# A change to a kernel

A Trainium2 kernel in raw Bass. Each change is traced through the code before it is run; then its result is given, and at the end why.

## The inputs

The reference program's inputs, by name, type and shape:

~~~text
r_bottom_output: float32 [512, 128]
ids: int32 [512, 26]
tbl_0: float32 [125000, 128]
tbl_1: float32 [12500, 128]
tbl_2: float32 [1250, 128]
tbl_3: float32 [1000, 128]
tbl_4: float32 [1000, 128]
tbl_5: float32 [1000, 128]
tbl_6: float32 [12500, 128]
tbl_7: float32 [1000, 128]
tbl_8: float32 [1000, 128]
tbl_9: float32 [1250, 128]
tbl_10: float32 [1000, 128]
tbl_11: float32 [12500, 128]
tbl_12: float32 [1250, 128]
tbl_13: float32 [1250, 128]
tbl_14: float32 [12500, 128]
tbl_15: float32 [12500, 128]
tbl_16: float32 [1250, 128]
tbl_17: float32 [1250, 128]
tbl_18: float32 [12500, 128]
tbl_19: float32 [12500, 128]
tbl_20: float32 [1000, 128]
tbl_21: float32 [1250, 128]
tbl_22: float32 [12500, 128]
tbl_23: float32 [1250, 128]
tbl_24: float32 [1000, 128]
tbl_25: float32 [1000, 128]
W_top1: float32 [479, 512]
b_top1: float32 [512]
W_top2: float32 [512, 256]
b_top2: float32 [256]
W_top3: float32 [256, 1]
~~~

## The kernel

This version passes the check below.

~~~python
import concourse.bass as bass
from concourse import mybir
from contextlib import ExitStack
B = 512
D = 128
TABLES = 26
FEATURES = TABLES + 1
TILES = B // 128
LAST = TILES - 1
GROUPS = 32
BANK_GROUPS = GROUPS // 2
ROWS = COLS = FEATURES - 1
KTILES = 4
FIRST = FEATURES - 4 * KTILES
MOVES = [
    (range(6, 10), 0, 9, 0, 23),
    (range(2, 6), 0, 5, 1, 26),
    (range(1, 11, 9), 0, 6, 2, 26),
    (range(10, 11), 6, 10, 3, 26)]
BIAS_QUADRANT, BIAS_ROW = 3, 31
H1_AFTER, L2_AFTER = 2, 4
N1, N2 = 512, 256
K2 = N1 // 128
LOOKED_UP = [3, 4, 5, 7, 8, 10, 20, 24, 25]
LOOKED = len(LOOKED_UP)
VOCAB = 1000
VP = 125
VK = VOCAB // VP
FIRST_CHUNKS = 2
RING = 3
HOT_RING = 14
CHUNKS = KTILES + 1 + 2
CHUNK_RING = 2 * RING
SLOT_TABLE = [None] + LOOKED_UP + [f for f in range(TABLES) if f not in LOOKED_UP]
def dve_tiles(i):
    return VK - 1 - i % 2
def act_tiles_before(i):
    return i * VK - sum(dve_tiles(j) for j in range(i))
def gathered_slots(k):
    return [g for g in range(FIRST + 4 * k, FIRST + 4 * k + 4) if g > LOOKED]
BANKS = [k for k in range(-2, KTILES) if gathered_slots(k)]
def tower(nc, bottom, ids, hot_ids, tables, w1, w2, b2, w3, out):
    fp32, fp32r, i32 = mybir.dt.float32, mybir.dt.float32r, mybir.dt.int32
    ALU, ACT = mybir.AluOpType, mybir.ActivationFunctionType
    ctx = ExitStack()
    with ctx:
        def sb(name, shape, dt=fp32):
            return ctx.enter_context(nc.sbuf_tensor(name, shape, dt))
        def pb(name, shape):
            return ctx.enter_context(nc.psum_tensor(name, shape, fp32))
        def sem(name):
            return ctx.enter_context(nc.semaphore(name))
        idx = sb("idx", [128, TILES * TABLES], i32)
        hot = sb("hot", [VP, RING, B], i32)
        row0 = sb("row0", [VP, 1], i32)
        row0f = sb("row0f", [VP, 1])
        minus_k = sb("minus_k", [VP, 2])
        tab = sb("tab", [128, RING, VK, D])
        tab_hi = sb("tab_hi", [VP, 2, VK, D], fp32r)
        tab_lo = sb("tab_lo", [VP, 2, VK, D], fp32r)
        square = sb("square", [VP, B])
        onehot = sb("onehot", [VP, HOT_RING, B], fp32r)
        bot = sb("bot", [128, TILES, D])
        emb = sb("emb", [128, 2, TABLES - LOOKED, D])
        embT = sb("embT", [128, TILES, 128, FEATURES])
        bot_hi = sb("bot_hi", [128, TILES, 128], fp32r)
        bot_lo = sb("bot_lo", [128, TILES, 128], fp32r)
        prod = sb("prod", [128, KTILES, 128])
        stage = sb("stage", [FIRST - 1, FIRST - 1, 128])
        prod_hi = sb("prod_hi", [128, KTILES, 128], fp32r)
        prod_lo = sb("prod_lo", [128, KTILES, 128], fp32r)
        w_hi = sb("w_hi", [128, CHUNKS, N1], fp32r)
        w_lo = sb("w_lo", [128, CHUNKS, N1], fp32r)
        b2s = sb("b2s", [1, N2])
        w3s = sb("w3s", [128, N2])
        ones = sb("ones", [128, 128])
        ident = sb("ident", [128, 128])
        h1 = sb("h1", [128, N1])
        h1T_hi = sb("h1T_hi", [128, K2, 128], fp32r)
        h1T_lo = sb("h1T_lo", [128, K2, 128], fp32r)
        h2w = sb("h2w", [128, N2])
        y = sb("y", [128, TILES])
        pT = [pb(f"pT{i}", [128, 512]) for i in range(2)]
        pG = [pb(f"pG{i}", [128, 2, 512]) for i in range(2)]
        pH1 = pb("pH1", [128, N1])
        pH2 = pb("pH2", [128, N2])
        s_ids = sem("s_ids")
        s_hotids = [sem(f"s_hotids{i}") for i in range(LOOKED)]
        s_tab = [sem(f"s_tab{i}") for i in range(LOOKED)]
        s_bot = sem("s_bot")
        s_w = [sem(f"s_w{c}") for c in range(CHUNKS)]
        s_small = sem("s_small")
        s_ident0 = sem("s_ident0")
        s_ident = sem("s_ident")
        s_row0 = sem("s_row0")
        s_row0f = sem("s_row0f")
        s_rel = sem("s_rel")
        s_ones = sem("s_ones")
        s_prod1 = sem("s_prod1")
        s_row = [[sem(f"s_row{t}_{k}") for k in BANKS] for t in range(TILES)]
        s_tabhi = sem("s_tabhi")
        s_tablo = sem("s_tablo")
        s_hotv = sem("s_hotv")
        s_sq = sem("s_sq")
        s_hota = sem("s_hota")
        s_look = sem("s_look")
        s_lookc = sem("s_lookc")
        s_bank = sem("s_bank")
        s_bankv = sem("s_bankv")
        s_banka = sem("s_banka")
        s_bothi = sem("s_bothi")
        s_botlo = sem("s_botlo")
        s_whi = sem("s_whi")
        s_wlo = sem("s_wlo")
        s_gram = sem("s_gram")
        s_gv = sem("s_gv")
        s_ga = sem("s_ga")
        s_stv = sem("s_stv")
        s_sta = sem("s_sta")
        s_moved = sem("s_moved")
        s_phi = sem("s_phi")
        s_plo = sem("s_plo")
        s_l1 = sem("s_l1")
        s_h1 = sem("s_h1")
        s_h1p = sem("s_h1p")
        s_h1hi = sem("s_h1hi")
        s_h1lo = sem("s_h1lo")
        s_l2 = sem("s_l2")
        s_y = sem("s_y")
        s_out = sem("s_out")
        block = ctx.enter_context(nc.Block())
        w1_hi, w1_lo = w_hi[:, 0:KTILES + 1, :], w_lo[:, 0:KTILES + 1, :]
        w2_hi, w2_lo = (w[:, KTILES + 1:, :].rearrange("p c (k n) -> p (c k) n", n=N2) for w in (w_hi, w_lo))
        def bank_slots(t, i):
            slots = gathered_slots(BANKS[i])
            return embT[:, t, :, slots[0]:slots[-1] + 1].rearrange("d p f -> d f p")
        def bank(t, i):
            return pT[(t * len(BANKS) + i) % 2][:, 0:128 * len(gathered_slots(BANKS[i]))].rearrange(
                "d (f p) -> d f p", p=128)
        def hot_rows(i, k):
            return onehot[:, (i * VK + k) % HOT_RING, :]
        def wait_hot_free(engine, i, k):
            if i * VK + k >= HOT_RING:
                engine.wait_ge(s_look, i * VK + k - HOT_RING + 1)
        def chunk(c):
            table = (LOOKED + (c % CHUNK_RING) // 2) % RING
            return tab[:, table, VK // 2 * (c % 2):VK // 2 * (c % 2 + 1), :].rearrange("p k d -> p (k d)")
        def even(t, i):
            return (t * len(BANKS) + i) % 2 == 0
        def gram_blocks(t):
            return pG[t % 2][:, :, 0:BANK_GROUPS * COLS].rearrange("p b (i c) -> p b i c", c=COLS)
        def copy_first(copy, blocks, quadrants):
            n = FIRST - 1
            for s in quadrants:
                last = copy(stage[:, :, s::4].rearrange("p k (b i) -> p b i k", b=2),
                            blocks[32 * s:32 * s + n, :, :, 0:n])
            return last
        def copy_columns(copy, blocks, quadrants):
            for s in quadrants:
                for j in range(4):
                    rows = FEATURES - 4 + j
                    last = copy(prod[32 * j:32 * j + rows, :, s::4].rearrange("p k (b i) -> p b i k", b=2),
                                blocks[32 * s:32 * s + rows, :, :, FIRST - 1 + j::4])
            return last
        @block.sync
        def _(sp):
            def load_lookup(i):
                if i >= RING:
                    sp.wait_ge(s_look, (i - RING + 1) * VK)
                sp.dma_start(hot[:, i % RING, :], hot_ids[i:i + 1, :].broadcast_to([VP, B])).then_inc(s_hotids[i], 16)
                sp.dma_start(tab[0:VP, i % RING, :, :], tables[LOOKED_UP[i]].rearrange(
                    "(p k) d -> p k d", k=VK)).then_inc(s_tab[i], 16)
            def load_weights(c):
                if c < CHUNK_RING:
                    sp.wait_ge(s_look, (LOOKED - RING + c // 2 + 1) * VK)
                else:
                    sp.wait_ge(s_wlo, c - CHUNK_RING + 1)
                if c <= KTILES:
                    dst, src = chunk(c), w1[:, c, :]
                else:
                    dst = chunk(c).rearrange("p (k n) -> p k n", n=N2)
                    src = w2.rearrange("(k p) n -> p k n", p=128)[:, 2 * (c - KTILES - 1):2 * (c - KTILES), :]
                sp.dma_start(dst, src).then_inc(s_w[c], 16)
            sp.dma_start(idx[:, :], ids.rearrange("(p t) f -> p (t f)", t=TILES)).then_inc(s_ids, 16)
            sp.dma_start(tab[0:VP, 0, :, :], tables[LOOKED_UP[0]].rearrange(
                "(p k) d -> p k d", k=VK)).then_inc(s_tab[0], 16)
            sp.dma_start(bot[:, :, :], bottom.rearrange("(p t) d -> p t d", t=TILES)).then_inc(s_bot, 16)
            load_lookup(1)
            load_lookup(2)
            sp.dma_start(b2s[:, :], b2.unsqueeze(0)).then_inc(s_small, 16)
            sp.dma_start(w3s[:, :], w3.rearrange("n o -> o n").broadcast_to([128, N2])).then_inc(s_small, 16)
            for i in range(RING, LOOKED):
                load_lookup(i)
            for c in range(CHUNKS):
                load_weights(c)
            for t in range(TILES):
                sp.wait_ge(s_stv, t + 1)
                sp.wait_ge(s_sta, t + 1)
                if t > 0:
                    sp.wait_ge(s_phi, t)
                    sp.wait_ge(s_plo, t)
                for columns, f0, f1, j, row in MOVES:
                    sp.dma_start(prod[32 * j + row:32 * j + row + f1 - f0, 0:len(columns), :],
                                 stage[f0:f1, columns[0] - 1:columns[-1]:columns.step, :]).then_inc(s_moved, 16)
            sp.wait_ge(s_y, TILES)
            sp.dma_start(out.rearrange("(p t) o -> p (t o)", t=TILES), y[:, :]).then_inc(s_out, 16)
            sp.wait_ge(s_out, 16)
        @block.gpsimd
        def _(pool):
            nc.gpsimd.iota(row0[:, :], [[0, 1]], base=0, channel_multiplier=VK).then_inc(s_row0, 1)
            nc.gpsimd.memset(ident[:, :], 0.0).then_inc(s_ident0, 1)
            pool.wait_ge(s_ident0, 1)
            nc.gpsimd.affine_select(out=ident[:, :], in_=ident[:, :], compare_op=ALU.not_equal, fill=1.0,
                                    base=0, pattern=[[-1, 128]], channel_multiplier=1).then_inc(s_ident, 1)
            pool.wait_ge(s_ids, 16)
            for t in range(TILES):
                for i, k in enumerate(BANKS):
                    if t >= 2:
                        pool.wait_ge(s_bank, 1 + (t - 2) * len(BANKS) + i + 1)
                    for g in gathered_slots(k):
                        f = SLOT_TABLE[g]
                        c = t * TABLES + f
                        nc.gpsimd.indirect_dma_start(
                            out=emb[:, t % 2, g - LOOKED - 1, :], out_offset=None, in_=tables[f],
                            in_offset=bass.IndirectOffsetOnAxis(ap=idx[:, c:c + 1], axis=0),
                        ).then_inc(s_row[t][i], 16)
        @block.vector
        def _(dve):
            def copy_bank(t, i):
                if even(t, i):
                    dve.wait_ge(s_bank, 1 + t * len(BANKS) + i + 1)
                    nc.vector.tensor_copy(bank_slots(t, i), bank(t, i)).then_inc(s_bankv, 1)
            def subtract(lo, whole, hi):
                return nc.vector.tensor_tensor(lo, whole, hi, ALU.subtract)
            def low_products(t):
                if t > 0:
                    dve.wait_ge(s_l1, t)
                dve.wait_ge(s_gv, t + 1)
                dve.wait_ge(s_phi, t + 1)
                subtract(prod_lo[:, :, :], prod[:, :, :], prod_hi[:, :, :]).then_inc(s_plo, 1)
            def copy_gram(t):
                dve.wait_ge(s_gram, t + 1)
                if t == 0:
                    dve.wait_ge(s_prod1, 1)
                else:
                    dve.wait_ge(s_phi, t)
                    dve.wait_ge(s_plo, t)
                    dve.wait_ge(s_moved, 16 * len(MOVES) * t)
                copy_first(nc.vector.tensor_copy, gram_blocks(t), (0, 1)).then_inc(s_stv, 1)
                copy_columns(nc.vector.tensor_copy, gram_blocks(t), (0, 1)).then_inc(s_gv, 1)
            def low_weights(c0, c1):
                for c in range(c0, c1):
                    dve.wait_ge(s_whi, c + 1)
                    subtract(w_lo[:, c, :], chunk(c), w_hi[:, c, :]).then_inc(s_wlo, 1)
            def split_h1(t):
                dve.wait_ge(s_h1p, t + 1)
                if t > 0:
                    dve.wait_ge(s_l2, t)
                whole = pG[t % 2][:, 0, :].rearrange("p (k b) -> p k b", b=128)
                nc.vector.tensor_copy(h1T_hi[:, :, :], whole).then_inc(s_h1hi, 1)
                dve.wait_ge(s_h1hi, t + 1)
                subtract(h1T_lo[:, :, :], whole, h1T_hi[:, :, :]).then_inc(s_h1lo, 1)
            def layer3(t):
                dve.wait_ge(s_l2, t + 1)
                if t == 0:
                    dve.wait_ge(s_small, 32)
                else:
                    dve.wait_ge(s_y, t)
                nc.vector.scalar_tensor_tensor(out=h2w[:, :], in0=pH2[:, :], scalar=0.0, in1=w3s[:, :],
                                               op0=ALU.max, op1=ALU.mult, accum_out=y[:, t:t + 1]).then_inc(s_y, 1)
            for m in range(2):
                nc.vector.memset(minus_k[:, m:m + 1], -float(VK - 2 + m))
            nc.vector.memset(ones[:, :], 1.0).then_inc(s_ones, 1)
            dve.wait_ge(s_row0, 1)
            nc.vector.tensor_copy(row0f[:, :], row0[:, :]).then_inc(s_row0f, 1)
            dve.wait_ge(s_row0f, 1)
            for i in range(LOOKED):
                dve.wait_ge(s_hotids[i], 16)
                nc.vector.tensor_scalar(hot[:, i % RING, :], hot[:, i % RING, :], row0f[:, :], None,
                                        ALU.subtract).then_inc(s_rel, 1)
                dve.wait_ge(s_rel, i + 1)
                for k in range(dve_tiles(i)):
                    wait_hot_free(dve, i, k)
                    nc.vector.tensor_scalar(hot_rows(i, k), hot[:, i % RING, :], float(k), None,
                                            ALU.is_equal).then_inc(s_hotv, 1)
                dve.wait_ge(s_tabhi, i + 1)
                if i >= 2:
                    dve.wait_ge(s_look, (i - 1) * VK)
                subtract(tab_lo[:, i % 2, :, :], tab[0:VP, i % RING, :, :], tab_hi[:, i % 2, :, :]).then_inc(s_tablo, 1)
                if 2 <= i < 2 + len(BANKS):
                    copy_bank(0, i - 2)
            low_weights(0, FIRST_CHUNKS)
            for i in range(LOOKED - 2, len(BANKS)):
                copy_bank(0, i)
            dve.wait_ge(s_bothi, 1)
            subtract(bot_lo[:, :, :], embT[:, :, :, 0], bot_hi[:, :, :]).then_inc(s_botlo, 1)
            low_weights(FIRST_CHUNKS, KTILES + 1)
            for i in range(0, len(BANKS)):
                copy_bank(1, i)
            for t in range(TILES):
                copy_gram(t)
                if t > 0:
                    for i in range(len(BANKS)):
                        if i == H1_AFTER:
                            split_h1(t - 1)
                        if t < LAST:
                            copy_bank(t + 1, i)
                else:
                    low_weights(KTILES + 1, CHUNKS)
                low_products(t)
                if t > 0:
                    layer3(t - 1)
            split_h1(LAST)
            layer3(LAST)
        @block.scalar
        def _(act):
            def copy_bank(t, i):
                if not even(t, i):
                    act.wait_ge(s_bank, 1 + t * len(BANKS) + i + 1)
                    nc.scalar.copy(bank_slots(t, i), bank(t, i)).then_inc(s_banka, 1)
            def start_lookup(i):
                act.wait_ge(s_tab[i], 16)
                if i >= 2:
                    act.wait_ge(s_look, (i - 1) * VK)
                nc.scalar.copy(tab_hi[:, i % 2, :, :], tab[0:VP, i % RING, :, :]).then_inc(s_tabhi, 1)
                act.wait_ge(s_rel, i + 1)
                for k in range(dve_tiles(i), VK):
                    n = act_tiles_before(i) + k - dve_tiles(i)
                    if n > 0:
                        act.wait_ge(s_hota, n)
                    nc.scalar.activation(square[:, :], hot[:, i % RING, :], ACT.Square,
                                         bias=minus_k[:, k - VK + 2:k - VK + 3]).then_inc(s_sq, 1)
                    act.wait_ge(s_sq, n + 1)
                    wait_hot_free(act, i, k)
                    nc.scalar.activation(hot_rows(i, k), square[:, :], ACT.Relu,
                                         bias=ones[0:VP, 0:1], scale=-1.0).then_inc(s_hota, 1)
            def high_weights(c0, c1):
                for c in range(c0, c1):
                    act.wait_ge(s_w[c], 16)
                    nc.scalar.copy(w_hi[:, c, :], chunk(c)).then_inc(s_whi, 1)
            def high_products(t):
                if t > 0:
                    act.wait_ge(s_l1, t)
                act.wait_ge(s_gv, t + 1)
                act.wait_ge(s_ga, t + 1)
                act.wait_ge(s_moved, 16 * len(MOVES) * (t + 1))
                nc.scalar.copy(prod_hi[:, :, :], prod[:, :, :]).then_inc(s_phi, 1)
            def copy_gram(t):
                act.wait_ge(s_gram, t + 1)
                if t == 0:
                    act.wait_ge(s_prod1, 1)
                else:
                    act.wait_ge(s_phi, t)
                    act.wait_ge(s_plo, t)
                    act.wait_ge(s_moved, 16 * len(MOVES) * t)
                copy_first(nc.scalar.copy, gram_blocks(t), (2, 3)).then_inc(s_sta, 1)
                copy_columns(nc.scalar.copy, gram_blocks(t), (2, 3)).then_inc(s_ga, 1)
            def relu(t):
                act.wait_ge(s_l1, t + 1)
                if t > 0:
                    act.wait_ge(s_h1p, t)
                nc.scalar.activation(h1[:, :], pH1[:, :], ACT.Relu).then_inc(s_h1, 1)
            act.dma_start(hot[:, 0, :], hot_ids[0:1, :].broadcast_to([VP, B])).then_inc(s_hotids[0], 16)
            act.wait_ge(s_ones, 1)
            nc.scalar.copy(prod[:, :, :], ones[:, :].unsqueeze(1).broadcast_to([128, KTILES, 128])).then_inc(s_prod1, 1)
            start_lookup(0)
            for i in range(LOOKED):
                if i + 1 < LOOKED:
                    start_lookup(i + 1)
                else:
                    high_weights(0, FIRST_CHUNKS)
                if i == 0:
                    act.wait_ge(s_bank, 1)
                    nc.scalar.copy(embT[:, :, :, 0], pT[1][:, :].rearrange("d (t p) -> d t p", p=128)).then_inc(s_banka, 1)
                act.wait_ge(s_look, (i + 1) * VK)
                nc.scalar.copy(embT[:, :, :, 1 + i], pG[i % 2][:, 0, :].rearrange(
                    "d (t p) -> d t p", p=128)).then_inc(s_lookc, 1)
                if 0 < i <= len(BANKS):
                    copy_bank(0, i - 1)
            act.wait_ge(s_banka, 1)
            nc.scalar.copy(bot_hi[:, :, :], embT[:, :, :, 0]).then_inc(s_bothi, 1)
            high_weights(FIRST_CHUNKS, KTILES + 1)
            for i in range(0, len(BANKS)):
                copy_bank(1, i)
            for t in range(TILES):
                copy_gram(t)
                if t > 0:
                    relu(t - 1)
                    if t < LAST:
                        for i in range(len(BANKS)):
                            copy_bank(t + 1, i)
                else:
                    high_weights(KTILES + 1, CHUNKS)
                high_products(t)
            relu(LAST)
        @block.tensor
        def _(pe):
            def transpose_bank(t, i):
                slots = gathered_slots(BANKS[i])
                pe.wait_ge(s_row[t][i], 16 * len(slots))
                n = (t * len(BANKS) + i) // 2
                if not even(t, i):
                    pe.wait_ge(s_banka, 1 + n)
                elif n > 0:
                    pe.wait_ge(s_bankv, n)
                for m, g in enumerate(slots):
                    last = nc.tensor.transpose(bank(t, i)[:, m, :], emb[:, t % 2, g - LOOKED - 1, :], ident[:, :])
                last.then_inc(s_bank, 1)
            def banks_copied(t, n):
                total = t * len(BANKS) + n
                pe.wait_ge(s_bankv, (total + 1) // 2)
                pe.wait_ge(s_banka, 1 + total // 2)
            def gram(t, groups):
                for i in groups:
                    for s in range(4):
                        p = 4 * i + s
                        last = nc.tensor.matmul(
                            gram_blocks(t)[32 * s:32 * s + ROWS, i // BANK_GROUPS, i % BANK_GROUPS, :],
                            embT[:, t, p, 0:ROWS], embT[:, t, p, 1:FEATURES], start=True, stop=True)
                    if i == GROUPS - 1:
                        last.then_inc(s_gram, 1)
            def terms(psum, a_hi, a_lo, b_hi, b_lo, start, stop, lo_ready):
                K = a_lo.shape[1]
                for k in range(K):
                    nc.tensor.matmul(psum, a_hi[:, k, :], b_hi[:, k, :], start=start and k == 0, stop=False)
                    nc.tensor.matmul(psum, a_hi[:, k, :], b_lo[:, k, :], start=False, stop=False)
                lo_ready()
                for k in range(K):
                    last = nc.tensor.matmul(psum, a_lo[:, k, :], b_hi[:, k, :], start=False, stop=stop and k == K - 1)
                return last
            def layer1(t):
                if t == 0:
                    pe.wait_ge(s_wlo, KTILES + 1)
                    pe.wait_ge(s_bothi, 1)
                else:
                    pe.wait_ge(s_h1, t)
                terms(pH1[:, :], bot_hi[:, t:t + 1, :], bot_lo[:, t:t + 1, :], w1_hi[:, KTILES:, :],
                      w1_lo[:, KTILES:, :], True, False, lambda: pe.wait_ge(s_botlo, 1))
                pe.wait_ge(s_phi, t + 1)
                terms(pH1[:, :], prod_hi, prod_lo, w1_hi, w1_lo, False, True,
                      lambda: pe.wait_ge(s_plo, t + 1)).then_inc(s_l1, 1)
            def transpose_h1(t):
                pe.wait_ge(s_h1, t + 1)
                for n in range(K2):
                    last = nc.tensor.transpose(pG[t % 2][:, 0, 128 * n:128 * (n + 1)],
                                               h1[:, 128 * n:128 * (n + 1)], ident[:, :])
                last.then_inc(s_h1p, 1)
            def layer2(t):
                if t == 0:
                    pe.wait_ge(s_wlo, CHUNKS)
                    pe.wait_ge(s_small, 32)
                    pe.wait_ge(s_ones, 1)
                else:
                    pe.wait_ge(s_y, t)
                nc.tensor.matmul(pH2[:, :], ones[0:1, :], b2s[:, :], start=True, stop=False)
                pe.wait_ge(s_h1hi, t + 1)
                terms(pH2[:, :], h1T_hi, h1T_lo, w2_hi, w2_lo, False, True,
                      lambda: pe.wait_ge(s_h1lo, t + 1)).then_inc(s_l2, 1)
            for i in range(LOOKED):
                if i >= 2:
                    pe.wait_ge(s_lookc, i - 1)
                pe.wait_ge(s_tabhi, i + 1)
                for k in range(VK):
                    if k < dve_tiles(i):
                        pe.wait_ge(s_hotv, i * VK - act_tiles_before(i) + k + 1)
                    else:
                        pe.wait_ge(s_hota, act_tiles_before(i) + k - dve_tiles(i) + 1)
                    nc.tensor.matmul(pG[i % 2][:, 0, :], tab_hi[:, i % 2, k, :], hot_rows(i, k),
                                     start=(k == 0), stop=False)
                pe.wait_ge(s_tablo, i + 1)
                for k in range(VK):
                    nc.tensor.matmul(pG[i % 2][:, 0, :], tab_lo[:, i % 2, k, :], hot_rows(i, k),
                                     start=False, stop=(k == VK - 1)).then_inc(s_look, 1)
                if i == 0:
                    pe.wait_ge(s_ident, 1)
                    pe.wait_ge(s_bot, 16)
                    for t in range(TILES):
                        last = nc.tensor.transpose(pT[1][:, 128 * t:128 * (t + 1)], bot[:, t, :], ident[:, :])
                    last.then_inc(s_bank, 1)
                elif i <= len(BANKS):
                    transpose_bank(0, i - 1)
            pe.wait_ge(s_lookc, LOOKED)
            for t in range(TILES):
                banks_copied(t, len(BANKS))
                if t == 0:
                    share = -(-GROUPS // len(BANKS))
                    for i in range(len(BANKS)):
                        gram(0, range(share * i, min(share * (i + 1), GROUPS)))
                        transpose_bank(1, i)
                else:
                    gram(t, range(GROUPS))
                    layer1(t - 1)
                    for i in range(len(BANKS)):
                        if i == H1_AFTER:
                            transpose_h1(t - 1)
                        if i == L2_AFTER:
                            layer2(t - 1)
                        if t < LAST:
                            transpose_bank(t + 1, i)
            layer1(LAST)
            transpose_h1(LAST)
            layer2(LAST)
def weight_rows():
    import numpy as np
    zero = FEATURES * (FEATURES - 1) // 2 + D + 1
    feature = [0] + [f + 1 for f in SLOT_TABLE[1:]]
    rows = np.full((4, 32, KTILES + 1), zero)
    place = {(f, g): ((g - FIRST) % 4, f, (g - FIRST) // 4) for g in range(FIRST, FEATURES) for f in range(g)}
    for columns, f0, f1, j, row in MOVES:
        place.update({(f, g): (j, row + f - f0, k) for k, g in enumerate(columns) for f in range(f0, min(f1, g))})
    for (f, g), at in place.items():
        a, b = sorted((feature[f], feature[g]))
        rows[at] = a * (2 * FEATURES - a - 1) // 2 + b - a - 1
    rows[BIAS_QUADRANT, BIAS_ROW, 0] = zero - 1
    rows = rows.reshape(128, KTILES + 1)
    rows[:, KTILES] = zero - 1 - D + np.arange(D)
    return rows
def kernel(**inputs):
    import numpy as np
    import concourse.bacc as bacc
    from concourse import mybir
    from concourse.bass_utils import run_bass_kernel_spmd as run
    nc = bacc.Bacc("TRN2", target_bir_lowering=False, num_devices=1)
    w1 = np.asarray(inputs["W_top1"])
    b1 = np.asarray(inputs["b_top1"])
    ids = np.asarray(inputs["ids"])
    arrays = {"bottom": inputs["r_bottom_output"], "ids": ids}
    arrays["hot_ids"] = ids.reshape(128, TILES, TABLES).transpose(2, 1, 0)[LOOKED_UP].reshape(LOOKED, B)
    arrays.update({f"tbl_{f}": inputs[f"tbl_{f}"] for f in range(TABLES)})
    arrays["w1"] = np.concatenate([w1, b1[None], np.zeros_like(b1[None])])[weight_rows()]
    arrays.update({"w2": inputs["W_top2"], "b2": inputs["b_top2"], "w3": inputs["W_top3"]})
    arrays = {name: np.ascontiguousarray(a) for name, a in arrays.items()}
    aps = {name: nc.dram_tensor(name, a.shape, mybir.dt.from_np(a.dtype), kind="ExternalInput").ap()
           for name, a in arrays.items()}
    out = nc.dram_tensor("out", (B, 1), mybir.dt.float32, kind="ExternalOutput").ap()
    tower(nc, aps["bottom"], aps["ids"], aps["hot_ids"], [aps[f"tbl_{f}"] for f in range(TABLES)],
          aps["w1"], aps["w2"], aps["b2"], aps["w3"], out)
    r = run(nc, [arrays], core_ids=[0])
    return r.results[0]["out"]
~~~

## The check

Each version is built for the chip and then run in the instruction-level simulator with its race detector on. The run must end, and the outputs must be finite and agree with the reference within bounds. A version can fail by a data race, a semaphore race, a deadlock, NaN or inf, wrong values, a read of memory that it has not written, or a refusal by the build. The simulator fills memory that was never written with NaN and refuses most reads of bytes that still belong to an earlier tile. The race detector takes semaphore waits and drains, with what follows from them, as order. Queue order serves between TensorE's matmuls and transposes, except in the row-tile case below; on another engine it does not order a compute instruction's write after an earlier compute instruction's read, whatever the distance. It also counts as data races, when nothing orders them, two engines on one PSUM bank and 32-partition quadrant, reads included; two matmuls from different row tiles of one tiling mode into one bank and quadrant; and two Pool instructions in which different Q7 cores both read or both write the same 16 partitions, the cores being counted from each operand's start partition. A wait on an engine's compute instruction covers its earlier compute instructions. Most reads of SBUF or PSUM bytes last written under another tensor's name are refused, padding included.

## Change 1, to the kernel above

~~~diff
--- before.py
+++ after.py
@@ -13,12 +13,11 @@
 KTILES = 4
 FIRST = FEATURES - 4 * KTILES
 MOVES = [
-    (range(6, 10), 0, 9, 0, 23),
-    (range(2, 6), 0, 5, 1, 26),
-    (range(1, 11, 9), 0, 6, 2, 26),
-    (range(10, 11), 6, 10, 3, 26)]
+    (range(7, 11), 0, 10, 0, 14),
+    (range(3, 7), 0, 6, 0, 24),
+    (range(1, 3), 0, 2, 0, 30)]
 BIAS_QUADRANT, BIAS_ROW = 3, 31
-H1_AFTER, L2_AFTER = 2, 4
+H1_AFTER = 2
 N1, N2 = 512, 256
 K2 = N1 // 128
 LOOKED_UP = [3, 4, 5, 7, 8, 10, 20, 24, 25]
@@ -36,9 +35,7 @@
     return VK - 1 - i % 2
 def act_tiles_before(i):
     return i * VK - sum(dve_tiles(j) for j in range(i))
-def gathered_slots(k):
-    return [g for g in range(FIRST + 4 * k, FIRST + 4 * k + 4) if g > LOOKED]
-BANKS = [k for k in range(-2, KTILES) if gathered_slots(k)]
+BANKS = [range(max(end - 4, LOOKED + 1), end) for end in range(FEATURES, LOOKED + 1, -4)][::-1]
 def tower(nc, bottom, ids, hot_ids, tables, w1, w2, b2, w3, out):
     fp32, fp32r, i32 = mybir.dt.float32, mybir.dt.float32r, mybir.dt.int32
     ALU, ACT = mybir.AluOpType, mybir.ActivationFunctionType
@@ -73,7 +70,10 @@
         w_lo = sb("w_lo", [128, CHUNKS, N1], fp32r)
         b2s = sb("b2s", [1, N2])
         w3s = sb("w3s", [128, N2])
+        b2_hi = sb("b2_hi", [1, N2], fp32r)
+        b2_lo = sb("b2_lo", [1, N2], fp32r)
         ones = sb("ones", [128, 128])
+        ones_r = sb("ones_r", [1, 128], fp32r)
         ident = sb("ident", [128, 128])
         h1 = sb("h1", [128, N1])
         h1T_hi = sb("h1T_hi", [128, K2, 128], fp32r)
@@ -90,6 +90,7 @@
         s_bot = sem("s_bot")
         s_w = [sem(f"s_w{c}") for c in range(CHUNKS)]
         s_small = sem("s_small")
+        s_b2 = sem("s_b2")
         s_ident0 = sem("s_ident0")
         s_ident = sem("s_ident")
         s_row0 = sem("s_row0")
@@ -97,7 +98,7 @@
         s_rel = sem("s_rel")
         s_ones = sem("s_ones")
         s_prod1 = sem("s_prod1")
-        s_row = [[sem(f"s_row{t}_{k}") for k in BANKS] for t in range(TILES)]
+        s_row = [[sem(f"s_row{t}_{k}") for k in range(len(BANKS))] for t in range(TILES)]
         s_tabhi = sem("s_tabhi")
         s_tablo = sem("s_tablo")
         s_hotv = sem("s_hotv")
@@ -132,10 +133,10 @@
         w1_hi, w1_lo = w_hi[:, 0:KTILES + 1, :], w_lo[:, 0:KTILES + 1, :]
         w2_hi, w2_lo = (w[:, KTILES + 1:, :].rearrange("p c (k n) -> p (c k) n", n=N2) for w in (w_hi, w_lo))
         def bank_slots(t, i):
-            slots = gathered_slots(BANKS[i])
+            slots = BANKS[i]
             return embT[:, t, :, slots[0]:slots[-1] + 1].rearrange("d p f -> d f p")
         def bank(t, i):
-            return pT[(t * len(BANKS) + i) % 2][:, 0:128 * len(gathered_slots(BANKS[i]))].rearrange(
+            return pT[(t * len(BANKS) + i) % 2][:, 0:128 * len(BANKS[i])].rearrange(
                 "d (f p) -> d f p", p=128)
         def hot_rows(i, k):
             return onehot[:, (i * VK + k) % HOT_RING, :]
@@ -149,6 +150,8 @@
             return (t * len(BANKS) + i) % 2 == 0
         def gram_blocks(t):
             return pG[t % 2][:, :, 0:BANK_GROUPS * COLS].rearrange("p b (i c) -> p b i c", c=COLS)
+        def h1_turned(t, half):
+            return pG[t % 2][:, half, 0:256].rearrange("p (k b) -> p k b", b=128)
         def copy_first(copy, blocks, quadrants):
             n = FIRST - 1
             for s in quadrants:
@@ -158,9 +161,10 @@
         def copy_columns(copy, blocks, quadrants):
             for s in quadrants:
                 for j in range(4):
-                    rows = FEATURES - 4 + j
+                    first = FIRST + 4 * j
+                    rows = first + 3
                     last = copy(prod[32 * j:32 * j + rows, :, s::4].rearrange("p k (b i) -> p b i k", b=2),
-                                blocks[32 * s:32 * s + rows, :, :, FIRST - 1 + j::4])
+                                blocks[32 * s:32 * s + rows, :, :, first - 1:first + 3])
             return last
         @block.sync
         def _(sp):
@@ -182,8 +186,9 @@
                     src = w2.rearrange("(k p) n -> p k n", p=128)[:, 2 * (c - KTILES - 1):2 * (c - KTILES), :]
                 sp.dma_start(dst, src).then_inc(s_w[c], 16)
             sp.dma_start(idx[:, :], ids.rearrange("(p t) f -> p (t f)", t=TILES)).then_inc(s_ids, 16)
-            sp.dma_start(tab[0:VP, 0, :, :], tables[LOOKED_UP[0]].rearrange(
-                "(p k) d -> p k d", k=VK)).then_inc(s_tab[0], 16)
+            for k in (0, VK // 2):
+                sp.dma_start(tab[0:VP, 0, k:k + VK // 2, :], tables[LOOKED_UP[0]].rearrange(
+                    "(p k) d -> p k d", k=VK)[:, k:k + VK // 2, :]).then_inc(s_tab[0], 16)
             sp.dma_start(bot[:, :, :], bottom.rearrange("(p t) d -> p t d", t=TILES)).then_inc(s_bot, 16)
             load_lookup(1)
             load_lookup(2)
@@ -214,10 +219,10 @@
                                     base=0, pattern=[[-1, 128]], channel_multiplier=1).then_inc(s_ident, 1)
             pool.wait_ge(s_ids, 16)
             for t in range(TILES):
-                for i, k in enumerate(BANKS):
+                for i, slots in enumerate(BANKS):
                     if t >= 2:
                         pool.wait_ge(s_bank, 1 + (t - 2) * len(BANKS) + i + 1)
-                    for g in gathered_slots(k):
+                    for g in slots:
                         f = SLOT_TABLE[g]
                         c = t * TABLES + f
                         nc.gpsimd.indirect_dma_start(
@@ -252,19 +257,16 @@
                 for c in range(c0, c1):
                     dve.wait_ge(s_whi, c + 1)
                     subtract(w_lo[:, c, :], chunk(c), w_hi[:, c, :]).then_inc(s_wlo, 1)
-            def split_h1(t):
-                dve.wait_ge(s_h1p, t + 1)
-                if t > 0:
-                    dve.wait_ge(s_l2, t)
-                whole = pG[t % 2][:, 0, :].rearrange("p (k b) -> p k b", b=128)
-                nc.vector.tensor_copy(h1T_hi[:, :, :], whole).then_inc(s_h1hi, 1)
-                dve.wait_ge(s_h1hi, t + 1)
-                subtract(h1T_lo[:, :, :], whole, h1T_hi[:, :, :]).then_inc(s_h1lo, 1)
+            def low_h1(t):
+                for half in range(2):
+                    dve.wait_ge(s_h1hi, 2 * t + half + 1)
+                    if t > 0:
+                        dve.wait_ge(s_l2, t)
+                    subtract(h1T_lo[:, 2 * half:2 * half + 2, :], h1_turned(t, half),
+                             h1T_hi[:, 2 * half:2 * half + 2, :]).then_inc(s_h1lo, 1)
             def layer3(t):
                 dve.wait_ge(s_l2, t + 1)
-                if t == 0:
-                    dve.wait_ge(s_small, 32)
-                else:
+                if t > 0:
                     dve.wait_ge(s_y, t)
                 nc.vector.scalar_tensor_tensor(out=h2w[:, :], in0=pH2[:, :], scalar=0.0, in1=w3s[:, :],
                                                op0=ALU.max, op1=ALU.mult, accum_out=y[:, t:t + 1]).then_inc(s_y, 1)
@@ -294,6 +296,11 @@
                 copy_bank(0, i)
             dve.wait_ge(s_bothi, 1)
             subtract(bot_lo[:, :, :], embT[:, :, :, 0], bot_hi[:, :, :]).then_inc(s_botlo, 1)
+            dve.wait_ge(s_small, 32)
+            nc.vector.tensor_copy(ones_r[:, :], ones[0:1, :]).then_inc(s_b2, 1)
+            nc.vector.tensor_copy(b2_hi[:, :], b2s[:, :]).then_inc(s_b2, 1)
+            dve.wait_ge(s_b2, 2)
+            subtract(b2_lo[:, :], b2s[:, :], b2_hi[:, :]).then_inc(s_b2, 1)
             low_weights(FIRST_CHUNKS, KTILES + 1)
             for i in range(0, len(BANKS)):
                 copy_bank(1, i)
@@ -302,15 +309,15 @@
                 if t > 0:
                     for i in range(len(BANKS)):
                         if i == H1_AFTER:
-                            split_h1(t - 1)
+                            low_h1(t - 1)
                         if t < LAST:
                             copy_bank(t + 1, i)
+                low_products(t)
+                if t > 0:
+                    layer3(t - 1)
                 else:
                     low_weights(KTILES + 1, CHUNKS)
-                low_products(t)
-                if t > 0:
-                    layer3(t - 1)
-            split_h1(LAST)
+            low_h1(LAST)
             layer3(LAST)
         @block.scalar
         def _(act):
@@ -319,7 +326,10 @@
                     act.wait_ge(s_bank, 1 + t * len(BANKS) + i + 1)
                     nc.scalar.copy(bank_slots(t, i), bank(t, i)).then_inc(s_banka, 1)
             def start_lookup(i):
-                act.wait_ge(s_tab[i], 16)
+                if i == 0:
+                    act.wait_ge(s_tab[0], 32)
+                else:
+                    act.wait_ge(s_tab[i], 16)
                 if i >= 2:
                     act.wait_ge(s_look, (i - 1) * VK)
                 nc.scalar.copy(tab_hi[:, i % 2, :, :], tab[0:VP, i % RING, :, :]).then_inc(s_tabhi, 1)
@@ -357,9 +367,17 @@
                 copy_columns(nc.scalar.copy, gram_blocks(t), (2, 3)).then_inc(s_ga, 1)
             def relu(t):
                 act.wait_ge(s_l1, t + 1)
-                if t > 0:
-                    act.wait_ge(s_h1p, t)
-                nc.scalar.activation(h1[:, :], pH1[:, :], ACT.Relu).then_inc(s_h1, 1)
+                for half in range(2):
+                    if t > 0:
+                        act.wait_ge(s_h1p, 2 * (t - 1) + half + 1)
+                    cols = slice(N1 // 2 * half, N1 // 2 * (half + 1))
+                    nc.scalar.activation(h1[:, cols], pH1[:, cols], ACT.Relu).then_inc(s_h1, 1)
+            def high_h1(t):
+                for half in range(2):
+                    act.wait_ge(s_h1p, 2 * t + half + 1)
+                    if t > 0:
+                        act.wait_ge(s_l2, t)
+                    nc.scalar.copy(h1T_hi[:, 2 * half:2 * half + 2, :], h1_turned(t, half)).then_inc(s_h1hi, 1)
             act.dma_start(hot[:, 0, :], hot_ids[0:1, :].broadcast_to([VP, B])).then_inc(s_hotids[0], 16)
             act.wait_ge(s_ones, 1)
             nc.scalar.copy(prod[:, :, :], ones[:, :].unsqueeze(1).broadcast_to([128, KTILES, 128])).then_inc(s_prod1, 1)
@@ -386,17 +404,20 @@
                 copy_gram(t)
                 if t > 0:
                     relu(t - 1)
-                    if t < LAST:
-                        for i in range(len(BANKS)):
+                    for i in range(len(BANKS)):
+                        if i == H1_AFTER:
+                            high_h1(t - 1)
+                        if t < LAST:
                             copy_bank(t + 1, i)
-                else:
+                high_products(t)
+                if t == 0:
                     high_weights(KTILES + 1, CHUNKS)
-                high_products(t)
             relu(LAST)
+            high_h1(LAST)
         @block.tensor
         def _(pe):
             def transpose_bank(t, i):
-                slots = gathered_slots(BANKS[i])
+                slots = BANKS[i]
                 pe.wait_ge(s_row[t][i], 16 * len(slots))
                 n = (t * len(BANKS) + i) // 2
                 if not even(t, i):
@@ -419,43 +440,44 @@
                             embT[:, t, p, 0:ROWS], embT[:, t, p, 1:FEATURES], start=True, stop=True)
                     if i == GROUPS - 1:
                         last.then_inc(s_gram, 1)
-            def terms(psum, a_hi, a_lo, b_hi, b_lo, start, stop, lo_ready):
+            def terms(psum, a_hi, a_lo, b_hi, b_lo, start, stop, hi_ready, lo_ready):
                 K = a_lo.shape[1]
                 for k in range(K):
+                    hi_ready(k)
                     nc.tensor.matmul(psum, a_hi[:, k, :], b_hi[:, k, :], start=start and k == 0, stop=False)
                     nc.tensor.matmul(psum, a_hi[:, k, :], b_lo[:, k, :], start=False, stop=False)
-                lo_ready()
                 for k in range(K):
+                    lo_ready(k)
                     last = nc.tensor.matmul(psum, a_lo[:, k, :], b_hi[:, k, :], start=False, stop=stop and k == K - 1)
                 return last
             def layer1(t):
                 if t == 0:
                     pe.wait_ge(s_wlo, KTILES + 1)
-                    pe.wait_ge(s_bothi, 1)
-                else:
-                    pe.wait_ge(s_h1, t)
+                else:
+                    pe.wait_ge(s_h1, 2 * t)
                 terms(pH1[:, :], bot_hi[:, t:t + 1, :], bot_lo[:, t:t + 1, :], w1_hi[:, KTILES:, :],
-                      w1_lo[:, KTILES:, :], True, False, lambda: pe.wait_ge(s_botlo, 1))
-                pe.wait_ge(s_phi, t + 1)
+                      w1_lo[:, KTILES:, :], True, False,
+                      lambda k: pe.wait_ge(s_bothi, 1), lambda k: pe.wait_ge(s_botlo, 1))
                 terms(pH1[:, :], prod_hi, prod_lo, w1_hi, w1_lo, False, True,
-                      lambda: pe.wait_ge(s_plo, t + 1)).then_inc(s_l1, 1)
+                      lambda k: pe.wait_ge(s_phi, t + 1), lambda k: pe.wait_ge(s_plo, t + 1)).then_inc(s_l1, 1)
             def transpose_h1(t):
-                pe.wait_ge(s_h1, t + 1)
                 for n in range(K2):
-                    last = nc.tensor.transpose(pG[t % 2][:, 0, 128 * n:128 * (n + 1)],
-                                               h1[:, 128 * n:128 * (n + 1)], ident[:, :])
-                last.then_inc(s_h1p, 1)
+                    if n % 2 == 0:
+                        pe.wait_ge(s_h1, 2 * t + n // 2 + 1)
+                    last = nc.tensor.transpose(h1_turned(t, n // 2)[:, n % 2, :], h1[:, 128 * n:128 * (n + 1)], ident[:, :])
+                    if n % 2:
+                        last.then_inc(s_h1p, 1)
             def layer2(t):
                 if t == 0:
                     pe.wait_ge(s_wlo, CHUNKS)
-                    pe.wait_ge(s_small, 32)
-                    pe.wait_ge(s_ones, 1)
+                    pe.wait_ge(s_b2, 3)
                 else:
                     pe.wait_ge(s_y, t)
-                nc.tensor.matmul(pH2[:, :], ones[0:1, :], b2s[:, :], start=True, stop=False)
-                pe.wait_ge(s_h1hi, t + 1)
+                nc.tensor.matmul(pH2[:, :], ones_r[:, :], b2_hi[:, :], start=True, stop=False)
+                nc.tensor.matmul(pH2[:, :], ones_r[:, :], b2_lo[:, :], start=False, stop=False)
                 terms(pH2[:, :], h1T_hi, h1T_lo, w2_hi, w2_lo, False, True,
-                      lambda: pe.wait_ge(s_h1lo, t + 1)).then_inc(s_l2, 1)
+                      lambda k: pe.wait_ge(s_h1hi, 2 * t + 1 + k // 2),
+                      lambda k: pe.wait_ge(s_h1lo, 2 * t + 1 + k // 2)).then_inc(s_l2, 1)
             for i in range(LOOKED):
                 if i >= 2:
                     pe.wait_ge(s_lookc, i - 1)
@@ -483,20 +505,20 @@
             for t in range(TILES):
                 banks_copied(t, len(BANKS))
                 if t == 0:
-                    share = -(-GROUPS // len(BANKS))
+                    share = GROUPS // (len(BANKS) + 1)
                     for i in range(len(BANKS)):
-                        gram(0, range(share * i, min(share * (i + 1), GROUPS)))
+                        gram(0, range(share * i, share * (i + 1)))
                         transpose_bank(1, i)
+                    gram(0, range(share * len(BANKS), GROUPS))
                 else:
                     gram(t, range(GROUPS))
                     layer1(t - 1)
                     for i in range(len(BANKS)):
                         if i == H1_AFTER:
                             transpose_h1(t - 1)
-                        if i == L2_AFTER:
-                            layer2(t - 1)
                         if t < LAST:
                             transpose_bank(t + 1, i)
+                    layer2(t - 1)
             layer1(LAST)
             transpose_h1(LAST)
             layer2(LAST)
@@ -505,7 +527,7 @@
     zero = FEATURES * (FEATURES - 1) // 2 + D + 1
     feature = [0] + [f + 1 for f in SLOT_TABLE[1:]]
     rows = np.full((4, 32, KTILES + 1), zero)
-    place = {(f, g): ((g - FIRST) % 4, f, (g - FIRST) // 4) for g in range(FIRST, FEATURES) for f in range(g)}
+    place = {(f, g): ((g - FIRST) // 4, f, (g - FIRST) % 4) for g in range(FIRST, FEATURES) for f in range(g)}
     for columns, f0, f1, j, row in MOVES:
         place.update({(f, g): (j, row + f - f0, k) for k, g in enumerate(columns) for f in range(f0, min(f1, g))})
     for (f, g), at in place.items():
~~~

### Trace

1. Hunks in order.
- `MOVES` drops to three entries, all into `prod` quadrant 0. `L2_AFTER` goes.
- `BANKS` becomes a list of ranges, replacing `gathered_slots`.
- `b2_hi`, `b2_lo`, `ones_r` and `s_b2` are added. `s_row` is indexed by number.
- `h1_turned` spreads transposed `h1` over both banks of `pG[t % 2]`.
- `copy_columns` takes four adjacent columns per quadrant.
- The first table load becomes two DMAs on `s_tab[0]`.
- Vector: `low_h1` replaces `split_h1`, the bias is split, and `low_weights(5, 7)` moves after `low_products(0)`.
- Scalar: `relu` works in halves, `high_h1` is new, and `high_products(0)` precedes the w2 weights.
- Tensor: `terms` takes per-k waits, `transpose_h1` increments twice, bias matmuls are fp32r, `share` changes, and `layer2` moves to the end of the trip.
- `weight_rows` swaps `//` and `%`.

2. Do the new banks equal the old? FIRST is 11 and LOOKED is 9. The ends 27, 23, 19, 15, 11 give 23-26, 19-22, 15-18, 11-14 and `range(10, 11)`, which are then reversed. The old list gave [10], 11-14, and so on to 23-26. There are still five banks with the same parity. Every printed use of `gathered_slots` and `L2_AFTER` is replaced.

3. Does the product layout match the weights? For j=0, `first`=11, `rows`=14, and columns 10:14 are g=11..14. For j=3, `first`=23, `rows`=26, columns 22:26. Each destination and source is [rows, 2, 16, 4]. `place` puts (f, g) at quadrant (g-11)//4, row f, k=(g-11)%4; f is at most first+2, inside `rows`. The two sides agree.

4. Do the moves fit and cover g=1..10?
- `range(7, 11)`: stage columns 6:10, rows f 0..9, to prod rows 14..23.
- `range(3, 7)`: columns 2:6, f 0..5, to rows 24..29.
- `range(1, 3)`: columns 0:2, f 0..1, to rows 30..31.

Quadrant 0's column copies use rows 0..13, so nothing overlaps. All pairs f<g are included: g=10 has f 0..9, g=6 has f 0..5, g=2 has f 0..1. Entries with f≥g hold finite Gram values under the zero weight row. Rows never written by a copy keep the ones under `s_prod1`, and quadrant 3 row 31 remains the bias one. `s_moved` targets use `len(MOVES)`: 48, 96, 144, 192, always the full count.

5. Could a move overwrite `prod` while it is read? SP waits `s_phi, t` and `s_plo, t` for t>0. At t=0 it waits `s_stv` and `s_sta`, both following waits on `s_prod1`. The next `copy_first` waits for the old moves. Ordered.

6. The split table load: k=0 and k=4 write slices 0:4 and 4:8 of slot 0. ACT waits `s_tab[0], 32`, the sum of both DMAs. The Trainium skill's DMA page warns about partial counts on a shared semaphore; here only the complete sum is waited for. Vector reads `tab` only after `s_tabhi`.

7. Bias split. Who orders `ones` before the Vector copy to `ones_r`? The memset is earlier on the same engine, and `dve.wait_ge(s_row0f, 1)` waits on a later Vector instruction, which covers it. `b2s` is ordered by `s_small, 32`, both small loads complete. The subtract waits `s_b2, 2` and raises it to 3. `layer2(0)` waits for 3. `layer3` no longer waits `s_small`, yet Vector passed that wait earlier. The operands are [1,128] and [1,256], both fp32r written by Vector, the same kind of producer as the other fp32r operands. The first bias matmul starts the accumulation; the second and the later terms do not. Added space is 2,560 bytes per partition; the sum comes to about 193 KiB against 208.

8. Halved h1, trip t=0 first. `relu(0)` waits `s_l1` 1 and raises `s_h1` to 1, then 2. Transposes n=0,1 wait `s_h1` 1 and write bank 0 of `pG[0]`; n=1 raises `s_h1p` to 1. n=2,3 wait 2 and write bank 1. ACT's half 0 read waits `s_h1p` 1, so PE can be in bank 1 meanwhile: a different bank. Vector's half 0 waits `s_h1hi` 1, while ACT may read bank 1. Again they are apart, and each pair on the same bank is ordered.
For t=2: `relu` half 1 waits `s_h1p` 4, which transposes n=2,3 of t=1 gave. `high_h1(2)` waits 5 and 6 plus `s_l2` 2. For t=3 the final values are `s_h1` 8, `s_h1p` 8, `s_h1hi` 8.

9. Is `pG[t % 2]` free before the transpose, and kept until read? `layer1(t)` waits `s_phi, t+1` and `s_plo, t+1`, which follow the Gram copies `s_gv` and `s_ga`. The transpose then needs `s_h1` after `s_l1`. The next Gram into those banks is t+2, issued after `layer2(t)`, whose last trips wait `s_h1hi` and `s_h1lo` at 2t+2. Both readers have finished.

10. Does `layer2` read a half too early? k=0,1 wait 2t+1; k=2,3 wait 2t+2, for hi and lo alike. Refills of `h1T_hi` and `h1T_lo` wait `s_l2, t`. `layer1` waits `s_h1, 2 * t` before restarting `pH1`, so both relu halves have read it. `layer2` waits `s_y, t` before `pH2`.

11. Could the new order deadlock? Trip t≥1: PE runs Gram, layer 1, banks 0 and 1, `transpose_h1`, banks 2 to 4, then `layer2`. Bank 2 needs bank 0 copied and bank 3 needs bank 1; both copies precede `high_h1` and `low_h1`. Bank 4 needs copy 2, which sits after the h1 reads; from PE those need only transposes and, for t≥2, a `layer2`, all already issued. `layer3(t-1)` waits on `layer2(t-1)`, which needs nothing later. At t=LAST the bank calls vanish but the h1 calls remain.
At t=0 `high_products(0)` needs moves. SP reaches them after chunk 6, whose load waits `s_wlo` 1, raised long before. Then chunks 5 and 6 are split, and `layer2(0)` waits `s_wlo` 7 in PE's trip 1. No cycle.

12. Gram shares: 32//6=5 gives groups 0..24, then 25..31, so i=31 raises `s_gram` once. The removed `s_phi` wait in `layer1` returns through `hi_ready` at k=0, before the first `prod_hi` read.

13. No fault was met. The riskiest new access is Vector's read of `pG` half 0 beside PE and ACT on the other half; `dve.wait_ge(s_h1hi, 2 * t + half + 1)` and the separate banks close it. A smaller doubt remains over the one-row fp32r matmul, on which the Trainium skill does not say anything forbidding or allowing. The forecast is a pass.

Verdict before the run: it passes the check (chance of passing: 88 in 100).

### Result

The version passed the check.

## Why change 1 passed

A near version failed with a data race:

~~~text
PsumBankConflict: PSUM bank conflict (core 0): Activation READ(pH1) and the earlier DVE READ(pH1) both use PSUM bank 6, partitions 0-31, and nothing orders them: the earlier instruction is DVE instruction #119 and engine Activation is only synchronized with DVE instructions through #106.
Prior Instruction I-572 : DVE TensorScalarPtr wait:S[s_l1]>=1 out=[dt.float32@h1_set+256:[[512, 128], [1, 256]]] in=[dt.float32@pH1_set+256:[[512, 128], [1, 256]], 0] op0=AluOpType.max reverse0=False op1=AluOpType.bypass reverse1=False apply_transpose=False is_tensor_scalar_addr=False is_scalar_tensor_tensor=False is_tensor_tensor_scan=False negate_second_output=False  update:S[s_h1v]++1
[cut]
~~~

From that version to this one (the hunks that bear on the fault; 3 others are left out):

~~~diff
--- before.py
+++ after.py
@@ -259,9 +258,4 @@
                     dve.wait_ge(s_whi, c + 1)
                     subtract(w_lo[:, c, :], chunk(c), w_hi[:, c, :]).then_inc(s_wlo, 1)
-            def relu(t):
-                dve.wait_ge(s_l1, t + 1)
-                if t > 0:
-                    dve.wait_ge(s_h1p, 2 * t)
-                nc.vector.tensor_scalar(h1[:, N1 // 2:], pH1[:, N1 // 2:], 0.0, None, ALU.max).then_inc(s_h1v, 1)
             def low_h1(t):
                 for half in range(2):
@@ -314,5 +308,4 @@
                 copy_gram(t)
                 if t > 0:
-                    relu(t - 1)
                     for i in range(len(BANKS)):
                         if i == H1_AFTER:
@@ -376,7 +368,9 @@
             def relu(t):
                 act.wait_ge(s_l1, t + 1)
-                if t > 0:
-                    act.wait_ge(s_h1p, 2 * t - 1)
-                nc.scalar.activation(h1[:, 0:N1 // 2], pH1[:, 0:N1 // 2], ACT.Relu).then_inc(s_h1a, 1)
+                for half in range(2):
+                    if t > 0:
+                        act.wait_ge(s_h1p, 2 * (t - 1) + half + 1)
+                    cols = slice(N1 // 2 * half, N1 // 2 * (half + 1))
+                    nc.scalar.activation(h1[:, cols], pH1[:, cols], ACT.Relu).then_inc(s_h1, 1)
             def high_h1(t):
                 for half in range(2):
@@ -461,6 +455,5 @@
                     pe.wait_ge(s_wlo, KTILES + 1)
                 else:
-                    pe.wait_ge(s_h1a, t)
-                    pe.wait_ge(s_h1v, t)
+                    pe.wait_ge(s_h1, 2 * t)
                 terms(pH1[:, :], bot_hi[:, t:t + 1, :], bot_lo[:, t:t + 1, :], w1_hi[:, KTILES:, :],
                       w1_lo[:, KTILES:, :], True, False,
~~~

`pH1` is 512 fp32 columns, one 2 KiB bank, so halving `relu` in columns does not split the bank. The version holds because one engine reads both halves: in `for half in range(2):` ScalarE issues `nc.scalar.activation(h1[:, cols], pH1[:, cols], ACT.Relu)` for each. PE refills the bank only after `pe.wait_ge(s_h1, 2 * t)`, which counts both halves of the previous tile.

The near version gave columns 256 to 511 to VectorE, as `nc.vector.tensor_scalar(h1[:, N1 // 2:], pH1[:, N1 // 2:], 0.0, None, ALU.max)`, and left columns 0 to 255 to ScalarE. Both start after `s_l1`, and neither waits on the other. The message names DVE I-572, which waits `S[s_l1]>=1`, reads `pH1_set+256` and updates `s_h1v`; the ScalarE read is likely `relu(0)`, since its instruction is cut. The printed PE waits on `s_h1a` and `s_h1v` guard the refill, not the order of the two reads.

The deciding rule comes from the check: two engines on one PSUM bank and 32-partition quadrant conflict, reads included. The Trainium skill's PSUM page measured the same on trn2 for ScalarE and VectorE reads, disjoint columns included. The near version on a chip: not run.

The trace in hindsight. Step 10 treated the bank that mattered, but only its refill: `pH1` restarts only after "both relu halves have read it". Step 1 lists `relu` in halves under Scalar, but no step says that the pass rests on one engine reading both halves, which is what the near version broke; step 13 ranked the `pG` halves riskiest instead. Those lie in separate banks, and step 8's same-bank waits hold. Recounted: `s_h1`, `s_h1p` and `s_h1hi` end at 8, the move targets are 48, 96, 144 and 192, the Gram shares are groups 0 to 24 and 25 to 31, and space is 197,568 bytes, about 193 KiB. The pass settles step 13's doubt on the one-row fp32r matmul for the build and simulator only; on a chip it is not run.

To carry over. When work on a PSUM tile is split by columns, check whether the parts share a bank and which engines read them: two engines' reads of one bank and quadrant need an order between them, even on disjoint columns.
